# A change to a kernel

A Trainium2 kernel in raw Bass. Each change is traced through the code before it is run; then its result is given, and at the end why.

## The inputs

From the reference program:

~~~python
kernel_name = 'mk_sandwich_d1_jaxref_r8_baf5f8'
~~~

The reference program's inputs, by name, type and shape:

~~~text
L0_attn_x: float32 [4, 1024, 128]
L0_attn_w_qkv: float32 [384, 128]
L0_attn_w_out: float32 [128, 128]
L0_attn_sorf_signs: float32 [16, 4, 3, 64]
L0_attn_sorf_scales: float32 [16, 4, 64]
L0_ffn_gate_w: float32 [8, 128]
L0_ffn_gate_b: float32 [8]
L0_ffn_w1: float32 [8, 128, 512]
L0_ffn_b1: float32 [8, 512]
L0_ffn_w2: float32 [8, 512, 128]
L0_ffn_b2: float32 [8, 128]
~~~

## The kernel

This version passes the check below. Parts that the changes do not touch are left out, as marked.

~~~python
from contextlib import ExitStack
import numpy as np
import concourse.bass as bass
from concourse import mybir
F32 = mybir.dt.float32
F16 = mybir.dt.float16
I32 = mybir.dt.int32
U32 = mybir.dt.uint32
ALU = mybir.AluOpType
ACT = mybir.ActivationFunctionType
AX = mybir.AxisListType
P = 128
NC, L, E = 4, 1024, 128
NT = L // P
CH = 4
NH, D, M = 16, 8, 32
HG = P // M
NG = NH // HG
W = HG * (D + 1)
SP_ = 64
HALF = D // 2
GH = HG * HALF
SLOTS = 4
NX, HID = 8, 512
HC = HID // P
N = NC * L
TT = N // P
NB = (2 * N + NX * (P - 1)) // P
LN_EPS = 1e-5
DEN_EPS = 1e-6
# ... lines 31 to 39 stand in the diff
Y_SCALE = 1.0 / (X_SCALE * W1_SCALE * W2_SCALE)
UN = 8
LISTS = 24, 16, NB - 40
FIRST = 0, LISTS[0]
ROUNDS = -(-NB // UN)
HEAD = 5 * UN
def bc(ap, axis, n):
    shape = list(ap.shape)
    shape.insert(axis, n)
    return ap.unsqueeze(axis).to_broadcast(shape)
def tile(t, at):
    return t[:, at, :].rearrange("p o e -> p (o e)")
def rounds(engine, step, end, before=None, enter=None):
# ... lines 53 to 71 left out
def landed(b, i):
    return (b - i) * (16 // UN) + 16
def scattered(b, i):
    return (b - i) * (16 // UN)
def sandwich_kernel(nc, x, wqk, wv, wo, sgn1, sgn2, sgn3, scl, gate_w, gate_b, w1, b1, w2, b2,
                    had, hadp, hmask, smask, cost, sint, out):
# ... lines 78 to 84 stand in the diff
            return ctx.enter_context(nc.sbuf_tensor(name, shape, dt))
        def sem(name):
            return ctx.enter_context(nc.semaphore(name))
        bank = [ctx.enter_context(nc.psum_tensor(f"bank{i}", [P, 512], F32)) for i in range(8)]
        T_BANK, V_BANK, Z_BANK, S_BANK = bank[0], bank[1], bank[2], bank[3]
        QK_BANK, PHI_BANK = bank[4:6], bank[6:8]
        RT_BANK = V_BANK, QK_BANK[0], V_BANK, QK_BANK[1]
        ident, ident16 = sb("ident", [P, P]), sb("ident16", [P, P], F16)
        wqk_sb, wv_sb, wo_sb = sb("wqk_sb", [P, 2 * E]), sb("wv_sb", [P, E]), sb("wo_sb", [P, E])
        wo_mean = sb("wo_mean", [P, 2])
# ... lines 95 to 108 stand in the diff
        qphi = sb("qphi", [P, NG, L])
        early = qphi[:, :, :].rearrange("p g l -> p (g l)")
        scl_sb = early[:, 0:NH * M]
        u3 = early[0:SP_, 512:1024].rearrange("p (g s h x) -> p g s h x", g=NG, s=SLOTS, h=2)
# ... lines 113 to 119 stand in the diff
        rc, rs_ = rope_sb[:, 0:2, :], rope_sb[:, 2:4, :]
        rot = sb("rot", [P, 2, 512])
        rot4 = sb("rot4", [P, NT, 2, NG, SLOTS, 2 * GH], F16)
# ... lines 123 to 127 left out
        qT, kT = sb("qT", [P, NG, L], F16), sb("kT", [P, NG, L], F16)
        kphi = sb("kphi", [P, NT, NH * M])
        s_sb = sb("s_sb", [P, NG * (NG + 1) * W])
        den = sb("den", [P, 2, 4, 2, NH])
# ... lines 132 to 140 stand in the diff
        b2_high = att[0:SP_, 0:CH, :].rearrange("p t e -> p (t e)").bitcast(F16)
        b1_two = x2T[0:NX, 0, :]
# ... lines 143 to 154 left out
        tie, seg = sb("tie", [P, NX]), sb("seg", [P, NX])
# ... lines 156 to 163 stand in the diff
        used = sb("used", [1, len(LISTS) + 1, NX])
        base, dbase = sb("base", [1, NX + 1]), sb("dbase", [1, NX])
        ones8 = sb("ones8", [1, NX])
        segs = sb("segs", [1, NX + 1])
# ... lines 168 to 179 stand in the diff
        at = WA + WB
        hid = taken[:, at:at + 2 * HID].bitcast(F16).rearrange("p (q s f) -> p q s f", q=2, s=2)
        at += 2 * HID
        xgT = taken[:, at:at + 2 * P].bitcast(F16).rearrange("p (q s t) -> p q s t", q=2, s=2)
        xg = rope_sb[:, :, :].rearrange("p a f -> p (a f)")[:, 0:UN * RW].rearrange("p (i w) -> p i w", i=UN)
        y_sb = rot[:, :, :].rearrange("p a f -> p (a f)").rearrange("p (i e) -> p i e", i=UN)
        XG_BANK, H_BANK, Y_BANK = bank[4], bank[5:7], bank[7]
        y_all = wt[:, :, :].rearrange("p x f -> p (x f)").bitcast(F32)[:, 0:2 * TT * E]\
            .rearrange("p (t k e) -> p t k e", t=TT, k=2)
# ... lines 189 to 195 stand in the diff
            "ln1_var", "ln1_rstd", "xn_ready", "xt_done", "xt_copied", "qk_done", "v_done", "rope_read",
            "rh_ready", "rl_ready", "rot_ready", "sq_done", "nrm_ready", "e_ready", "v_copied", "vext_ready",
            "rt_done", "rt_copied", "pk_done", "ek_done", "s_done", "s_ready", "pq_done", "eq_done",
# ... lines 199 to 205 stand in the diff
            "f_var", "f_rstd", "f_bias", "f_norm", "o_ready", "o_st")}
        S = type("Sems", (), s)
        block = ctx.enter_context(nc.Block())
        LAST = NC - 1
        @block.sync
        def _(sp):
            sp.dma_start(x_sb[:, 0:NT, :], x_d[:, 0:NT, :]).then_inc(S.x_first, 16)
            sp.dma_start(wqk_sb[:, :], wqk).then_inc(S.ld_proj, 16)
            sp.dma_start(wv_sb[:, :], wv).then_inc(S.ld_proj, 16)
            for dst, src in ((had_sb[:, :], had), (hadp_sb[:, :], hadp), (s2_sb[:, :], sgn2),
                             (s3_sb[:, :], sgn3), (s1_sb[:, :], sgn1.to_broadcast([SP_, P])),
                             (hm_sb[:, :], hmask), (scl_sb[:, :], scl.to_broadcast([P, NH * M]))):
                sp.dma_start(dst, src).then_inc(S.ld_set, 16)
            sp.dma_start(cos_sb[:, :, :], cost).then_inc(S.ld_cos, 16)
            sp.dma_start(sin_sb[:, :, :, :], sint).then_inc(S.ld_sin, 16)
            sp.dma_start(x_sb[:, NT:, :], x_d[:, NT:, :]).then_inc(S.x_rest, 16)
            for dst, src in ((wo_sb[:, :], wo), (sm_sb[:, :], smask), (gw_sb[:, :], gate_w),
                             (gb_sb[:, :], gate_b.to_broadcast([P, NX]))):
                sp.dma_start(dst, src).then_inc(S.ld_gate, 16)
            for half in range(2):
                sp.dma_start(b2_two[32 * half:32 * half + 1, :],
# ... lines 227 to 256 stand in the diff
            def load_block(n, i):
                if isinstance(n, int) and n in FIRST:
                    list_of(FIRST.index(n))
                at = slice(n, n + 1) if isinstance(n, int) else bass.ds(n, 1)
                _, (first,) = nc.values_load_multi_w_load_instructions(
                    row_i[0:1, at], engines=(sp.engine,), min_val=0, max_val=NX * SEG + PAD - P)
                if not (isinstance(n, int) and n < UN):
                    sp.wait_ge(s[f"s_land{i}"], scattered(n, i))
                sp.dma_start(xg[:, i, :], xs_d[bass.ds(first, P), :]).then_inc(s[f"g_land{i}"], 16)
            rounds(sp, load_block, NB, enter=lambda: list_of(2))
            for i in range(UN):
                sp.wait_ge(s[f"s_land{i}"], 16 * ((NB - i + UN - 1) // UN))
# ... lines 269 to 272 left out
            for k in range(CHUNKS):
                sp.wait_ge(S.o_ready, k + 1)
                sp.dma_start(out_d[:, CH * k:CH * k + CH, :], x_sb[:, CH * k:CH * k + CH, :]).then_inc(S.o_st, 16)
            sp.wait_ge(S.o_st, 16 * CHUNKS)
        @block.gpsimd
        def _(pool):
            own = [0]
            def settle(ins):
                ins.then_inc(S.pool_own, 1)
                own[0] += 1
                pool.wait_ge(S.pool_own, own[0])
            settle(pool.memset(ident[:, :], 0.0))
# ... lines 285 to 300 stand in the diff
                pool.memset(word_i[:, :], 0)
# ... lines 302 to 312 left out
                pool.affine_select(out=tri16[:, :], in_=tri16[:, :], compare_op=ALU.is_gt, fill=0.0,
                                   base=0, pattern=[[1, P]], channel_multiplier=-1)
                pool.iota(dst_tab[:, :], [[1, 2 * TT]], base=0, channel_multiplier=2 * TT)
                for t, pattern, b in ((tie, [[-1, NX]], NX), (seg, [[SEG, NX]], 0), (segs, [[SEG, NX + 1]], 0),
                                      (iota_b, [[1, UN * ROUNDS]], 0)):
# ... lines 318 to 323 stand in the diff
                    pool.wait_ge(S.rl_ready, 4 * c + p - 1)
                for h in range(2):
                    src = slice(h * E // 2, h * E // 2 + E // 2)
                    ins = pool.tensor_tensor(
# ... lines 328 to 333 left out
            def rot_low(c, p):
                pool.wait_ge(S.rh_ready, 4 * c + p + 1)
                parts = rot4[:, 2 * p:2 * p + 2, :, :, :, :].rearrange("p t a g s x -> p (t a g) s x")
                pool.tensor_tensor(parts[:, :, 1, :], rot[:, p % 2, :].rearrange("p (b x) -> p b x", x=2 * GH),
                                   parts[:, :, 0, :], ALU.subtract).then_inc(S.rl_ready, 1)
            def scale_v(c, h):
# ... lines 340 to 342 left out
                pool.tensor_tensor(
# ... lines 344 to 346 left out
                    ALU.mult).then_inc(S.vext_ready, 1)
            def send_row(c, t, k):
                h = t // CH
                if t % CH == 0 and k == 0:
# ... lines 351 to 357 stand in the diff
            def send_rows(c, t):
# ... lines 359 to 364 stand in the diff
                if c == -1:
# ... lines 366 to 371 stand in the diff
                        send_rows(c - 2, t)
                if nxt:
# ... lines 374 to 382 left out
                    scale_v(c + 1, 1)
# ... lines 384 to 394 stand in the diff
                    send_row(LAST, (n - 18) // 2, n % 2)
                pool.wait_ge(S.y_ready, n + 1)
# ... lines 397 to 403 stand in the diff
                    in_=y_sb[:, i, :], in_offset=None).then_inc(s[f"s_land{i}"], 16)
            rounds(pool, send_block, NB)
            def add_x2(k):
# ... lines 407 to 436 stand in the diff
                    act.wait_ge((S.rows_out0, S.rows_out1)[h], 16 * 2 * CH * c)
                act.activation(pay16[:, h, :, :, 0:P - 1, 0], bc(xn2[:, h, :, 0:P - 1], 2, 2), ACT.Copy,
                               scale=X_SCALE).then_inc(S.pay_high, 1)
            def gate_exp(c):
                act.wait_ge(S.sm_sub, c + 1)
# ... lines 442 to 450 stand in the diff
                act.activation(b1_half[:, 0:HID], b1_two, ACT.Copy, scale=W1_SCALE).then_inc(S.b1_first, 1)
                act.wait_ge(S.wb_zero, 1)
                act.activation(wt[0:1, :, WA + 2 * HID:], b2_two[0:1, :].rearrange("p (x o) -> p x o", x=NX),
                               ACT.Copy, scale=W2_SCALE).then_inc(S.b2_first, 1)
            def features_k(c, t):
                act.wait_ge(S.pk_done, NT * c + t + 1)
                act.activation(kphi[:, t, :], PHI_BANK[t % 2][:, :], ACT.Exp).then_inc(S.ek_done, 1)
            def features_q(c, j):
                act.wait_ge(S.pq_done, 2 * NG * c + j + 1)
                h, g = j // NG, j % NG
                act.activation(qphi[:, g, 512 * h:512 * h + 512], PHI_BANK[j % 2][:, :],
                               ACT.Exp).then_inc(S.eq_done, 1)
# ... lines 463 to 472 left out
            def factors(c, h):
# ... lines 474 to 478 left out
                act.activation(ek[:, ts, :], nrm[:, ts, 1, :], ACT.Exp, scale=-0.5).then_inc(S.e_ready, 1)
# ... lines 480 to 493 left out
            def step(c, prev, cur, nxt):
                if cur:
                    features_k(c, 0)
                    copy_rot(c, 0, 1)
                    features_k(c, 1)
# ... lines 499 to 507 stand in the diff
                    features_k(c, 3)
                    copy_rot(c, 3, 1)
                if c >= 2:
                    row_high(c - 2, 1)
# ... lines 512 to 520 stand in the diff
                    copy(V_BANK[:, :], xT[:, 0:512], S.xt_done, 2 * c + 3, S.xt_copied)
                    copy(T_BANK[:, :], xT[:, 512:1024], S.xt_done, 2 * c + 4, S.xt_copied)
                if cur:
# ... lines 524 to 541 left out
                if nxt:
                    copy_v(c + 1, 1)
                if cur:
# ... lines 545 to 552 stand in the diff
                    square(c + 1, 1)
# ... lines 554 to 582 left out
                if prev:
# ... lines 584 to 590 stand in the diff
                step(c, c >= 1, c >= 0, c < NC - 1)
            def ending(n):
# ... lines 593 to 606 stand in the diff
                    gate_exp(LAST)
                elif n == 17:
# ... lines 609 to 611 left out
            def block_step(n, i):
                fixed = isinstance(n, int)
                if fixed:
                    ending(n)
                if not (fixed and n >= NB):
                    act.wait_ge(S.xg_done, n + 1)
                    act.activation(xgT[:, i % 2, :, :],
                                   XG_BANK[:, P * (i % 2):P * (i % 2) + P].bitcast(F16)
                                   .rearrange("p (t two) -> p two t", two=2), ACT.Copy).then_inc(S.xg_copied, 1)
# ... lines 621 to 624 left out
                if not (fixed and n < 2):
                    k = (i - 2) % UN
                    act.wait_ge(S.y_done, n - 1)
                    if not (fixed and n < UN + 2):
                        act.wait_ge(s[f"s_land{k}"], scattered(n - 2, k))
# ... lines 630 to 649 stand in the diff
            pe.wait_ge(S.pool_const, 1)
            def transposes(dst, tiles, done):
                for i, src in enumerate(tiles):
                    ins = pe.transpose(dst[:, P * i:P * i + P], src, ident[:, :])
                ins.then_inc(done, 1)
# ... lines 655 to 672 left out
            def rot_transposes(c, p, q):
                dst = RT_BANK[p][:, :].bitcast(F16)
                for g in range(NG):
                    for t in range(2):
                        at = 2 * P * g + P * t
# ... lines 678 to 751 left out
            def rank(c):
                dst = T_BANK if c < LAST - 1 else S_BANK
                at = 0 if c < LAST - 1 else 256
# ... lines 755 to 901 left out
            def hidden(b, q):
                pe.wait_ge(S.xg_copied, b + 1)
                pe.wait_ge(S.w1_ready, b + 1)
                for c in range(HC):
                    dst = H_BANK[q][:, P * c:P * c + P]
# ... lines 907 to 911 left out
            def output(b, q):
# ... lines 913 to 916 left out
                dst = Y_BANK[:, P * q:P * q + P]
# ... lines 918 to 925 left out
            def block_step(n, i):
                fixed = isinstance(n, int)
# ... lines 928 to 935 left out
            pe.wait_ge(S.nu_read, 4 * NC)
            pe.wait_ge(S.route_const, 1)
            rounds(pe, block_step, NB + 2)
        @block.vector
        def _(dve):
            done = [0]
            def mark(ins):
                ins.then_inc(S.dve_done, 1)
                done[0] += 1
            def settle():
                dve.wait_ge(S.dve_done, done[0])
# ... lines 947 to 959 stand in the diff
                                            ALU.subtract, ALU.mult)
                ins.then_inc(finished, 1)
            def x_tiles(c, h):
                return [x_sb[:, NT * c + CH * h + t, :] for t in range(CH)]
            def rope(c, p):
# ... lines 965 to 971 left out
                for h in range(2):
                    dst, src = (b.rearrange("p (t a h f) -> p t a h f", t=2, a=2, h=2)[:, :, :, k]
                                for b, k in ((rs_[:, p % 2, :], h), (qk[:, :], 1 - h)))
                    ins = dve.tensor_tensor(dst, src, bc(sin_sb[:, 2 * p:2 * p + 2, h, :], 2, 2), ALU.mult)
# ... lines 976 to 982 left out
            def mask_sums(c):
                dve.wait_ge(S.s_done, c + 1)
                dve.tensor_tensor(s_sb[:, :].rearrange("p (g w) -> p g w", g=NG)[:, :, 0:W],
                                  S_BANK[:, 0:NG * W].rearrange("p (g w) -> p g w", g=NG),
                                  bc(sm_sb[:, :], 1, NG), ALU.mult).then_inc(S.s_ready, 1)
            def divide(c, n):
# ... lines 989 to 998 left out
                dve.tensor_tensor(
                    att[:, 2 * n:2 * n + 2, :].rearrange("p t (h d) -> p (t h) d", d=D),
                    nu.rearrange("p t h d -> p (t h) d")[:, :, 0:D],
# ... lines 1002 to 1008 stand in the diff
                    ins = dve.scalar_tensor_tensor(out=dst, in0=src[:, E * t:E * t + E], scalar=zr[:, h, t:t + 1],
                                                   in1=dst, op0=ALU.mult, op1=ALU.add)
# ... lines 1011 to 1017 stand in the diff
                    dve.wait_ge(S.pay_low, 2 * c + h - 1)
                normalise([xn2[:, h, t, :] for t in range(CH)], x_tiles(c, h), ymv, yr, h, S.xn2_ready)
            def row_low(c, h):
                dve.wait_ge(S.pay_high, 2 * c + h + 1)
                for k in range(2):
                    ins = dve.scalar_tensor_tensor(out=pay16[:, h, :, k, 0:P - 1, 1], in0=xn2[:, h, :, 0:P - 1],
# ... lines 1024 to 1026 left out
            def read_logits(c, h):
                dve.wait_ge(S.lg_done, 2 * c + h + 1)
                ins = dve.tensor_tensor(logit[:, NX * CH * h:NX * CH * h + NX * CH].rearrange("p (t e) -> p t e", e=NX),
# ... lines 1030 to 1040 left out
            def select(c):
                dve.wait_ge(S.lg_read, 2 * c + 2)
                if c == 0:
                    dve.wait_ge(S.route_const, 1)
# ... lines 1045 to 1053 left out
                dve.tensor_tensor(ex[:, NT * NX:], best[:, 1, :], best[:, 0, :], ALU.subtract).then_inc(S.sm_sub, 1)
                dve.wait_ge(S.masks, c + 1)
                dve.tensor_tensor(prior[:, c + 1, :], prior[:, c, :], part[:, :], ALU.add).then_inc(S.prior_set, 1)
            def place(c):
                src, at = (T_BANK, 0) if c < LAST - 1 else (S_BANK, 256)
# ... lines 1059 to 1064 stand in the diff
                        dve.wait_ge(q, 16 * 2 * CH * c)
            def set_slots(c):
                settle()
# ... lines 1068 to 1070 left out
                dve.tensor_copy(slot_u[:, :, :], slots[:, :, :]).then_inc(S.slots_set, 1)
            def set_gates(c):
# ... lines 1073 to 1080 left out
                dve.tensor_copy(pay[:, :, :, :, P].bitcast(I32),
                                dst_tab[:, 2 * NT * c:2 * NT * c + 2 * NT].rearrange("p (h t k) -> p h t k", h=2, k=2))\
                    .then_inc(S.meta_set, 1)
            def list_blocks(k):
                last = k == len(LISTS) - 1
                first, count = sum(LISTS[:k]), LISTS[k] if not last else UN * ROUNDS - sum(LISTS[:k])
# ... lines 1087 to 1094 stand in the diff
                link(dve.tensor_copy(nblk_i[:, :], src))
                link(dve.tensor_scalar(nblk_i[:, :], nblk_i[:, :], 7, None, ALU.arith_shift_right))
                link(dve.tensor_copy(have, nblk_i[:, :]))
                link(dve.tensor_tensor(left, have, used[:, k, :], ALU.subtract))
                link(dve.tensor_tensor_scan(upto, ones8[:, :], left, 0.0, ALU.mult, ALU.add))
                end = ends[:, 0, :]
# ... lines 1101 to 1105 left out
                link(dve.scalar_tensor_tensor(out=base[:, :], in0=ends[:, 1, :], scalar=float(P), in1=segs[:, :],
                                              op0=ALU.mult, op1=ALU.add))
# ... lines 1108 to 1135 stand in the diff
                    low_weights(e - 1)
                if e < NX:
                    centre_weights(e)
            def step(c, prev, cur, nxt):
                if prev:
# ... lines 1141 to 1147 stand in the diff
                    place(c - 2)
                if nxt:
                    dve.wait_ge(S.ln1_rstd, c + 2)
# ... lines 1151 to 1214 left out
            dve.memset(wt[:, :, WA + 2 * HID:], 0.0).then_inc(S.wb_zero, 1)
# ... lines 1216 to 1222 stand in the diff
            dve.wait_ge(S.ld_set, 7 * 16)
            link(dve.tensor_tensor(u1[:, :], hadp_sb[:, :], s1_sb[:, :], ALU.mult))
            def by_head(ap):
                return ap.rearrange("k (s h i) -> k s h i", s=2, i=HALF)
            for a in range(2):
                ins = dve.tensor_tensor(by_head(u2[:, :])[:, a], by_head(u1[:, :])[:, a],
                                        bc(s2_sb[:, :], 2, HALF), ALU.mult)
            ins.then_inc(S.u_ready, 1)
            dve.wait_ge(S.ld_cos, 16)
            dve.wait_ge(S.ld_sin, 16)
# ... lines 1233 to 1235 left out
            for a in range(2):
                for slot in range(SLOTS):
                    ins = dve.tensor_tensor(
# ... lines 1239 to 1275 left out
            def round_words(m):
                at = m // UN
                for k in range(2):
                    _, (value,) = nc.values_load_multi_w_load_instructions(
                        word_i[0:1, at + k:at + k + 1] if isinstance(m, int) else word_i[0:1, bass.ds(at + k, 1)],
                        engines=(dve.engine,), min_val=0, max_val=NX ** UN - 1)
# ... lines 1282 to 1329 left out
            def block_step(n, i):
# ... lines 1331 to 1333 left out
                dve.scalar_tensor_tensor(out=hid[:, i % 2, 1, :], in0=H_BANK[i % 2][:, :], scalar=0.0,
                                         in1=hid[:, i % 2, 0, :], op0=ALU.max, op1=ALU.subtract).then_inc(S.low_ready, 1)
# ... lines 1336 to 1338 left out
            dve.wait_ge(S.listed, 1)
# ... lines 1340 to 1345 left out
            def combine(k):
                q = k % 2
                dve.wait_ge(s[f"y_ld{k}"], 16)
                ts = slice(CH * k, CH * k + CH)
# ... lines 1350 to 1356 stand in the diff
                dve.scalar_tensor_tensor(out=zb[:, q, :], in0=zmv[:, q, :, 0], scalar=-1.0, in1=zr[:, q, :],
                                         op0=ALU.mult, op1=ALU.mult).then_inc(S.f_bias, 1)
# ... lines 1359 to 1363 left out
def _constants():
# ... lines 1365 to 1368 left out
    half, head, i = rows // (P // 2), rows // HALF % NH, rows % HALF
# ... lines 1370 to 1376 left out
    def tiles(a):
# ... lines 1378 to 1403 left out
~~~

## The check

Each version is built for the chip and then run in the instruction-level simulator with its race detector on. The run must end, and the outputs must be finite and agree with the reference within bounds. A version can fail by a data race, a semaphore race, a deadlock, NaN or inf, wrong values, a read of memory that it has not written, or a refusal by the build. The simulator fills memory that was never written with NaN and refuses most reads of bytes that still belong to an earlier tile.

## Change 1, to the kernel above

~~~diff
--- before.py
+++ after.py
@@ -31,9 +31,8 @@
 CHUNKS = TT // CH
 FAR = 1e30
 RW = P + 2
-SEG = N
+SEG = N + P
 PAD = 1024
-WIN = 2 * P
 WA = 2 * HID
 WB = 2 * HID + E
 X_SCALE, W1_SCALE, W2_SCALE = 4.0, 16.0, 32.0
@@ -78,7 +77,7 @@
     x_d = x.rearrange("(t p) e -> p t e", p=P)
     out_d = out.rearrange("(t p) e -> p t e", p=P)
     xs_d = nc.dram_tensor("token_rows", (NX * SEG + PAD, RW), F32, kind="Internal").ap()
-    y_d = nc.dram_tensor("y_rows", (2 * N + NX * WIN + PAD, E), F32, kind="Internal").ap()
+    y_d = nc.dram_tensor("y_rows", (2 * N + P, E), F32, kind="Internal").ap()
     y_v = y_d[0:2 * N, :].rearrange("(p r) e -> p r e", p=P)
     with ExitStack() as ctx:
         def sb(name, shape, dt=F32):
@@ -95,14 +94,14 @@
         gw_sb, gb_sb = sb("gw_sb", [P, NX]), sb("gb_sb", [P, NX])
         cos_sb, sin_sb = sb("cos_sb", [P, NT, HALF]), sb("sin_sb", [P, NT, 2, E // 2])
         sorf = sb("sorf", [P, NG, HG * M], F16)
-        eps_sb = sb("eps_sb", [P, 1])
+        mhalf = sb("mhalf", [P, 2, CH])
         carrier = sb("carrier", [P, 2])
         sm_sb = sb("sm_sb", [P, W])
         had_sb, hadp_sb = sb("had_sb", [SP_, SP_]), sb("hadp_sb", [SP_, P])
         s1_sb, s2_sb, s3_sb = sb("s1_sb", [SP_, P]), sb("s2_sb", [SP_, NH]), sb("s3_sb", [SP_, NH])
         hm_sb = sb("hm_sb", [P, HG])
         wt = sb("wt", [P, NX, WA + WB], F16)
-        stage = sb("stage", [P, 3, HID])
+        stage = sb("stage", [P, 2, 3, HID])
         sel = sb("sel", [P, P], F16)
         x_sb = sb("x_sb", [P, TT, E])
         eq_all = sb("eq_all", [P, TT, NH])
@@ -113,7 +112,7 @@
         u1, u2 = early[0:SP_, 1024:1024 + P], early[0:SP_, 1024 + P:1024 + 2 * P]
         t3 = early[:, 1024 + 2 * P:1024 + 3 * P].rearrange("p (g m) -> p g m", g=NG)
         bst, mv = sb("bst", [P, 2, CH, 6]), sb("mv", [P, 2, CH, 2])
-        rstd, rlog = sb("rstd", [P, 2, CH]), sb("rlog", [P, 2, CH])
+        vpe, rstd = sb("vpe", [P, 2, CH]), sb("rstd", [P, 2, CH])
         xn = sb("xn", [P, NT, E])
         xT = sb("xT", [P, L])
         rope_sb = sb("rope_sb", [P, 4, 512])
@@ -132,9 +131,9 @@
         att = sb("att", [P, NT, E])
         attT = sb("attT", [P, 2, 512])
         zst, zmv = sb("zst", [P, 2, CH, 6]), sb("zmv", [P, 2, CH, 2])
-        zr, zlog = sb("zr", [P, 2, CH]), sb("zlog", [P, 2, CH])
+        zvp, zr = sb("zvp", [P, 2, CH]), sb("zr", [P, 2, CH])
         yst, ymv = sb("yst", [P, 2, CH, 6]), sb("ymv", [P, 2, CH, 2])
-        yr, ylog = sb("yr", [P, 2, CH]), sb("ylog", [P, 2, CH])
+        yvp, yr = sb("yvp", [P, 2, CH]), sb("yr", [P, 2, CH])
         xn2 = sb("xn2", [P, 2, CH, E])
         x2T = sb("x2T", [P, 2, 512])
         b2_two = attT[0:SP_, :, :].rearrange("p a f -> p (a f)")
@@ -156,8 +155,7 @@
         dst_tab = sb("dst_tab", [P, 2 * TT], I32)
         pay = sb("pay", [P, 2, CH, 2, RW])
         pay16 = pay[:, :, :, :, 0:P].bitcast(F16).rearrange("p h t k (d two) -> p h t k d two", two=2)
-        blank = sb("blank", [P, NX, 2, RW])
-        blank_end = sb("blank_end", [P, PAD // P, 2])
+        blank = sb("blank", [P, RW])
         nblk = sb("nblk", [1, 6, NX])
         nblk_i = sb("nblk_i", [1, NX], I32)
         ends = sb("ends", [1, 2, NX + 1])
@@ -168,12 +166,10 @@
         iota_b = sb("iota_b", [1, UN * ROUNDS])
         pow8, word_f = sb("pow8", [1, UN]), sb("word_f", [1, ROUNDS])
         row_i, word_i = sb("row_i", [1, UN * ROUNDS], I32), sb("word_i", [1, ROUNDS + 1], I32)
-        spare = blank[0:1, :, :, :].rearrange("p x r w -> p (x r w)")
-        reach = spare[:, 0:UN * ROUNDS * NX].rearrange("p (b x) -> p b x", x=NX)
-        at = UN * ROUNDS * NX
-        row_f = spare[:, at:at + 2 * UN * ROUNDS].rearrange("p (k b) -> p k b", k=2)
-        at += 2 * UN * ROUNDS
-        eb_f = spare[:, at:at + UN * ROUNDS]
+        most = UN * ROUNDS - sum(LISTS[:2])
+        reach = sb("reach", [1, most, NX])
+        row_f, eb_f = sb("row_f", [1, 2, most]), sb("eb_f", [1, most])
+        cut_i = sb("cut_i", [1, NX], I32)
         taken = kphi[:, :, :].rearrange("p t f -> p (t f)")
         w1c = taken[:, 0:WA].bitcast(F16).rearrange("p (q f) -> p q f", q=2)
         w2c = taken[:, WA:WA + WB].bitcast(F16).rearrange("p (q f) -> p q f", q=2)
@@ -189,7 +185,7 @@
         zb = yr
         s = {k: sem(k) for k in (
             "x_first", "x_rest", "ld_set", "ld_proj", "ld_cos", "ld_sin", "ld_gate", "ld_b", "ld_w",
-            "pool_const", "pool_own", "act_own", "dve_done", "slot_zero", "route_const", "blank_set", "blanked",
+            "pool_const", "pool_own", "dve_done", "slot_zero", "route_const", "blank_set", "blanked",
             "wb_zero", "wo_centred", "b2_first", "b2_second", "b1_first", "b1_second", "b_placed",
             "w_sub", "w_high", "w_low", "sel_set",
             "t2_done", "t3_done", "u_ready", "sorf_ready",
@@ -199,7 +195,7 @@
             "nu_done", "nu_read", "at_done", "at_copied", "z_done", "z_read", "z_var",
             "z_rstd", "y_var", "y_rstd", "xn2_ready", "pay_high", "pay_low",
             "x2t_done", "x2t_copied", "lg_done", "lg_read", "masks", "sm_sub", "sm_exp", "prior_set",
-            "ranked", "rank_read", "counted", "slots_set", "meta_set", "rows_out0", "rows_out1", "listed",
+            "ranked", "rank_read", "counted", "slots_set", "meta_set", "rows_out0", "rows_out1", "listed", "cut_set",
             *(f"{k}_land{i}" for k in "gs" for i in range(UN)),
             "xg_done", "xg_copied", "w1_ready", "w2_ready", "h_done", "high_ready", "low_ready", "y_done", "y_ready",
             "carried", *(f"y_ld{k}" for k in range(CHUNKS)),
@@ -227,30 +223,31 @@
                              b2.rearrange("x o -> (x o)").unsqueeze(0)).then_inc(S.ld_b, 16)
             sp.dma_start(b1_two, b1).then_inc(S.ld_b, 16)
             def load_weights(e):
-                if e:
-                    sp.wait_ge(S.w_low, e)
-                sp.dma_start(stage[:, 0, :], w1[e, :, :]).then_inc(S.ld_w, 16)
-                sp.dma_start(stage[:, 1, :], w1[e, P - 1:P, :].to_broadcast([P, HID])).then_inc(S.ld_w, 16)
-                sp.dma_start(stage[:, 2, :].rearrange("p (c o) -> p c o", c=HC),
+                if e >= 2:
+                    sp.wait_ge(S.w_low, e - 1)
+                sp.dma_start(stage[:, e % 2, 0, :], w1[e, :, :]).then_inc(S.ld_w, 16)
+                sp.dma_start(stage[:, e % 2, 1, :], w1[e, P - 1:P, :].to_broadcast([P, HID])).then_inc(S.ld_w, 16)
+                sp.dma_start(stage[:, e % 2, 2, :].rearrange("p (c o) -> p c o", c=HC),
                              w2[e, :, :].rearrange("(c p) o -> p c o", p=P)).then_inc(S.ld_w, 16)
-            def blank_rows(e):
-                sp.dma_start(xs_d[SEG * e:SEG * e + SEG, :].rearrange("(c p r) w -> p c r w", p=P, r=2),
-                             bc(blank[:, e, :, :], 1, SEG // WIN)).then_inc(S.blanked, 16)
-            load_weights(0)
+            def blank_ends():
+                sp.wait_ge(S.cut_set, 1)
+                for e in range(NX):
+                    _, (cut,) = nc.values_load_multi_w_load_instructions(
+                        cut_i[0:1, e:e + 1], engines=(sp.engine,), min_val=0, max_val=NX * SEG - P)
+                    sp.dma_start(xs_d[bass.ds(cut, P), :], blank[:, :]).then_inc(S.blanked, 16)
+                sp.wait_ge(S.blanked, 16 * (NX + 1))
+            for e in range(NX):
+                load_weights(e)
             sp.wait_ge(S.blank_set, 1)
-            for e in range(NX):
-                blank_rows(e)
-                if e:
-                    load_weights(e)
-            end = xs_d[NX * SEG:, :].rearrange("(p r) w -> p r w", p=P)
-            sp.dma_start(end[:, :, 0:P], bc(blank[:, 0, 0, 0:P], 1, PAD // P)).then_inc(S.blanked, 16)
-            with nc.allow_non_contiguous_dma(reason="two words of a row"):
-                sp.dma_start(end[:, :, P:RW], blank_end[:, :, :]).then_inc(S.blanked, 16)
+            sp.dma_start(xs_d[NX * SEG:, :].rearrange("(r p) w -> p r w", p=P), bc(blank[:, :], 1, PAD // P))\
+                .then_inc(S.blanked, 16)
             sp.wait_ge(S.w_low, NX)
             sp.wait_ge(S.b1_second, 1)
             for e in range(NX):
                 sp.dma_start(wt[P - 1:P, e, 0:WA], b1_half[e:e + 1, :]).then_inc(S.b_placed, 16)
             def list_of(k):
+                if k == 2:
+                    blank_ends()
                 sp.wait_ge(S.listed, k + 1)
                 for q in (S.rows_out0, S.rows_out1):
                     sp.wait_ge(q, 16 * 2 * CH * (k + 2))
@@ -285,16 +282,14 @@
             settle(pool.affine_select(out=ident[:, :], in_=ident[:, :], compare_op=ALU.not_equal, fill=1.0,
                                       base=0, pattern=[[-1, P]], channel_multiplier=1))
             pool.memset(s_sb[:, :], 0.0)
-            pool.memset(eps_sb[:, :], LN_EPS)
+            pool.memset(mhalf[:, :, :], -0.5)
             pool.tensor_copy(ident16[:, :], ident[:, :]).then_inc(S.pool_const, 1)
             pool.memset(rot4[:, :, :, :, SLOTS - 1, :].rearrange("p t a g x -> p (t a g) x"), 0.0)\
                 .then_inc(S.slot_zero, 1)
             def blank_constants():
-                pool.memset(blank[:, :, :, :], 0.0)
-                settle(pool.memset(blank_end[:, :, :], 0.0))
-                pool.iota(blank[:, :, :, P].bitcast(I32), [[WIN, NX], [1, 2]], base=2 * N, channel_multiplier=2)
-                pool.iota(blank_end[:, :, 0].bitcast(I32), [[1, PAD // P]], base=2 * N + NX * WIN,
-                          channel_multiplier=PAD // P).then_inc(S.blank_set, 1)
+                settle(pool.memset(blank[:, :], 0.0))
+                pool.iota(blank[:, P:P + 1].bitcast(I32), [[1, 1]], base=2 * N, channel_multiplier=1)\
+                    .then_inc(S.blank_set, 1)
             def route_constants():
                 pool.memset(sel[:, :], 0.0)
                 pool.memset(pay[:, :, :, :, P - 1], 0.0)
@@ -318,6 +313,16 @@
                     ins = pool.iota(t[:, :], pattern, base=b, channel_multiplier=0,
                                     allow_small_or_imprecise_dtypes=True)
                 ins.then_inc(S.route_const, 1)
+            def inverse_root(var, dst, have, value, done):
+                pool.wait_ge(have, value)
+                half = mhalf[:, :, :] if len(var.shape) == 3 else mhalf[:, 0, :]
+                pool.tensor_tensor(dst, var, half, ALU.pow).then_inc(done, 1)
+            def x_root(c):
+                inverse_root(vpe[:, :, :], rstd[:, :, :], S.ln1_var, 2 * c + 2, S.ln1_rstd)
+            def z_root(c, h):
+                inverse_root(zvp[:, h, :], zr[:, h, :], S.z_var, 2 * c + h + 1, S.z_rstd)
+            def y_root(c, h):
+                inverse_root(yvp[:, h, :], yr[:, h, :], S.y_var, 2 * c + h + 1, S.y_rstd)
             def add_rotated(c, p):
                 pool.wait_ge(S.rope_read, 4 * c + p + 1)
                 if 4 * c + p >= 2:
@@ -351,7 +356,6 @@
                     pool.wait_ge(S.slots_set, c + 1)
                     pool.wait_ge(S.meta_set, c + 1)
                     pool.wait_ge(S.pay_low, 2 * c + h + 1)
-                    pool.wait_ge(S.blanked, 16 * (NX + 2))
                 pool.indirect_dma_start(
                     out=xs_d, out_offset=bass.IndirectOffsetOnAxis(ap=slot_u[:, k, t:t + 1], axis=0),
                     in_=pay[:, h, t % CH, k, :], in_offset=None).then_inc((S.rows_out0, S.rows_out1)[h], 16)
@@ -359,6 +363,13 @@
                 for k in range(2):
                     send_row(c, t, k)
             def step(c, prev, cur, nxt):
+                if prev:
+                    z_root(c - 1, 0)
+                if cur and nxt:
+                    x_root(c + 1)
+                if prev:
+                    y_root(c - 1, 0)
+                    z_root(c - 1, 1)
                 if nxt:
                     add_rotated(c + 1, 0)
                     add_rotated(c + 1, 1)
@@ -366,6 +377,9 @@
                     route_constants()
                 if nxt:
                     rot_low(c + 1, 0)
+                if prev:
+                    y_root(c - 1, 1)
+                if nxt:
                     rot_low(c + 1, 1)
                 if c >= 2:
                     for t in range(2):
@@ -384,11 +398,19 @@
                 if c >= 2:
                     for t in range(4, 8):
                         send_rows(c - 2, t)
+            x_root(0)
             blank_constants()
             for c in range(-1, NC):
                 step(c, c >= 1, c >= 0, c < NC - 1)
             def send_block(n, i):
                 fixed = isinstance(n, int)
+                if fixed and n == 0:
+                    z_root(LAST, 0)
+                    z_root(LAST, 1)
+                elif fixed and n == 1:
+                    y_root(LAST, 0)
+                elif fixed and n == 3:
+                    y_root(LAST, 1)
                 if fixed and 1 <= n <= 2 * NT:
                     send_row(LAST - 1, (n - 1) // 2, (n - 1) % 2)
                 if fixed and 18 <= n < 18 + 2 * NT:
@@ -397,7 +419,7 @@
                 if not fixed:
                     pool.wait_ge(S.carried, n - HEAD + 1)
                 if not fixed or n == HEAD - 1:
-                    pool.tensor_tensor(carrier[0:1, 1:2], eps_sb[0:1, :], eps_sb[0:1, :], ALU.add)\
+                    pool.tensor_tensor(carrier[0:1, 1:2], mhalf[0:1, 0, 0:1], mhalf[0:1, 0, 0:1], ALU.add)\
                         .then_inc(S.carried, 1)
                 pool.indirect_dma_start(
                     out=y_d, out_offset=bass.IndirectOffsetOnAxis(ap=xg[:, i, P:P + 1].bitcast(U32), axis=0),
@@ -407,30 +429,18 @@
                 pool.wait_ge(S.f_norm, k + 1)
                 ts = slice(CH * k, CH * k + CH)
                 pool.tensor_tensor(x_sb[:, ts, :], x_sb[:, ts, :], y_all[:, ts, 1, :], ALU.add).then_inc(S.o_ready, 1)
+            def final_root(k):
+                inverse_root(zvp[:, k % 2, :], zr[:, k % 2, :], S.f_var, k + 1, S.f_rstd)
+            final_root(0)
             for k in range(CHUNKS):
+                if k + 1 < CHUNKS:
+                    final_root(k + 1)
                 add_x2(k)
         @block.scalar
         def _(act):
-            own = [0]
             def copy(src, dst, have, value, done):
                 act.wait_ge(have, value)
                 act.activation(dst, src, ACT.Copy).then_inc(done, 1)
-            def inverse_root(var, log, dst, done, before):
-                if before > 0:
-                    act.wait_ge(done, before)
-                act.activation(log, var, ACT.Ln, bias=eps_sb[:, :]).then_inc(S.act_own, 1)
-                own[0] += 1
-                act.wait_ge(S.act_own, own[0])
-                act.activation(dst, log, ACT.Exp, scale=-0.5).then_inc(done, 1)
-            def x_root(c):
-                act.wait_ge(S.ln1_var, 2 * c + 2)
-                inverse_root(mv[:, :, :, 1], rlog[:, :, :], rstd[:, :, :], S.ln1_rstd, c)
-            def z_root(c, h):
-                act.wait_ge(S.z_var, 2 * c + h + 1)
-                inverse_root(zmv[:, h, :, 1], zlog[:, h, :], zr[:, h, :], S.z_rstd, 2 * c + h - 1)
-            def y_root(c, h):
-                act.wait_ge(S.y_var, 2 * c + h + 1)
-                inverse_root(ymv[:, h, :, 1], ylog[:, h, :], yr[:, h, :], S.y_rstd, 2 * c + h - 1)
             def row_high(c, h):
                 act.wait_ge(S.xn2_ready, 2 * c + h + 1)
                 if c:
@@ -442,9 +452,9 @@
                 act.activation(ex[:, :], ex[:, :], ACT.Exp).then_inc(S.sm_exp, 1)
             def high_weights(e):
                 act.wait_ge(S.ld_w, 48 * (e + 1))
-                act.activation(wt[:, e, WA:WA + HID], stage[:, 2, :], ACT.Copy, scale=W2_SCALE)
+                act.activation(wt[:, e, WA:WA + HID], stage[:, e % 2, 2, :], ACT.Copy, scale=W2_SCALE)
                 act.wait_ge(S.w_sub, e + 1)
-                act.activation(wt[:, e, 0:HID], stage[:, 0, :], ACT.Copy, scale=W1_SCALE).then_inc(S.w_high, 1)
+                act.activation(wt[:, e, 0:HID], stage[:, e % 2, 0, :], ACT.Copy, scale=W1_SCALE).then_inc(S.w_high, 1)
             def high_biases():
                 act.wait_ge(S.ld_b, 48)
                 act.activation(b2_high[32:33, :], b2_two[32:33, :], ACT.Copy, scale=W2_SCALE)
@@ -499,9 +509,6 @@
                     copy_rot(c, 1, 1)
                 if prev:
                     copy_att(c - 1, 1)
-                    z_root(c - 1, 0)
-                if cur and nxt:
-                    x_root(c + 1)
                 if cur:
                     features_k(c, 2)
                     copy_rot(c, 2, 1)
@@ -512,9 +519,6 @@
                 if cur:
                     features_k(c, 4)
                     features_k(c, 5)
-                if prev:
-                    y_root(c - 1, 0)
-                    z_root(c - 1, 1)
                 if c == 0:
                     high_weights(0)
                 if nxt:
@@ -545,8 +549,6 @@
                     features_q(c, 5)
                     features_q(c, 6)
                     features_q(c, 7)
-                if prev:
-                    y_root(c - 1, 1)
                 if c == 0:
                     high_weights(2)
                 if nxt:
@@ -584,7 +586,6 @@
                     row_high(c - 1, 0)
                     gate_exp(c - 1)
             act.wait_ge(S.pool_const, 1)
-            x_root(0)
             high_biases()
             act.wait_ge(S.slot_zero, 1)
             for c in range(-1, NC):
@@ -593,14 +594,8 @@
                 if n == 0:
                     copy_att(LAST, 1)
                     row_high(LAST - 1, 1)
-                elif n == 1:
-                    z_root(LAST, 0)
-                elif n == 3:
-                    y_root(LAST, 0)
-                    z_root(LAST, 1)
                 elif n == 5:
                     copy_x2(LAST, 0)
-                    y_root(LAST, 1)
                 elif n == 7:
                     copy_x2(LAST, 1)
                 elif n == 11:
@@ -630,20 +625,13 @@
                     act.activation(y_sb[:, k, :], Y_BANK[:, P * (i % 2):P * (i % 2) + P], ACT.Copy,
                                    scale=xg[:, k, P + 1:P + 2]).then_inc(S.y_ready, 1)
             rounds(act, block_step, NB + 2)
-            def final_root(k):
-                act.wait_ge(S.f_var, k + 1)
-                inverse_root(zmv[:, k % 2, :, 1], zlog[:, k % 2, :], zr[:, k % 2, :], S.f_rstd, k - 1)
             def final_normalise(k):
                 act.wait_ge(S.f_bias, k + 1)
                 for t in range(CH):
                     ins = act.activation(y_all[:, CH * k + t, 1, :], y_all[:, CH * k + t, 0, :], ACT.Identity,
                                          scale=zr[:, k % 2, t:t + 1], bias=zb[:, k % 2, t:t + 1])
                 ins.then_inc(S.f_norm, 1)
-            act.wait_ge(S.z_rstd, 2 * NC)
-            final_root(0)
             for k in range(CHUNKS):
-                if k + 1 < CHUNKS:
-                    final_root(k + 1)
                 final_normalise(k)
         @block.tensor
         def _(pe):
@@ -947,13 +935,14 @@
             def link(ins):
                 mark(ins)
                 settle()
-            def statistics(tiles, st, m, h, ready):
+            def statistics(tiles, st, m, v, h, ready):
                 for t, src in enumerate(tiles):
                     ins = dve.bn_stats(st[:, h, t, :], src)
                 link(ins)
                 for t in range(CH):
                     ins = dve.bn_aggr(m[:, h, t, :], st[:, h, t, :])
-                ins.then_inc(ready, 1)
+                link(ins)
+                dve.tensor_scalar(v[:, h, :], m[:, h, :, 1], LN_EPS, None, ALU.add).then_inc(ready, 1)
             def normalise(dst, src, m, r, h, finished):
                 for t in range(CH):
                     ins = dve.tensor_scalar(dst[t], src[t], m[:, h, t, 0:1], r[:, h, t:t + 1],
@@ -1002,7 +991,7 @@
                     bc(d3.rearrange("p t h -> p (t h)"), 2, D), ALU.mult).then_inc(S.nu_read, 1)
             def z_statistics(c, h, src=Z_BANK):
                 dve.wait_ge(S.z_done, 2 * c + h + 1)
-                statistics([src[:, E * t:E * t + E] for t in range(CH)], zst, zmv, h, S.z_var)
+                statistics([src[:, E * t:E * t + E] for t in range(CH)], zst, zmv, zvp, h, S.z_var)
             def add_z(c, h, src=Z_BANK):
                 dve.wait_ge(S.z_rstd, 2 * c + h + 1)
                 for t, dst in enumerate(x_tiles(c, h)):
@@ -1011,7 +1000,7 @@
                 ins.then_inc(S.z_read, 1)
             def y_statistics(c, h):
                 dve.wait_ge(S.z_read, 2 * c + h + 1)
-                statistics(x_tiles(c, h), yst, ymv, h, S.y_var)
+                statistics(x_tiles(c, h), yst, ymv, yvp, h, S.y_var)
             def y_normalise(c, h):
                 dve.wait_ge(S.y_rstd, 2 * c + h + 1)
                 if c:
@@ -1059,6 +1048,10 @@
                 dve.wait_ge(S.counted, c + 1)
                 mark(dve.tensor_tensor(tokens(slot_f[:, :]), tokens(src[:, at:at + NT * NX]), bc(seg[:, :], 1, NT), ALU.add))
                 dve.tensor_copy(nblk[:, 0, :], src[0:1, at + NT * NX:at + NT * NX + NX]).then_inc(S.rank_read, 1)
+                if c == LAST:
+                    dve.wait_ge(S.rank_read, c + 1)
+                    link(dve.tensor_tensor(nblk[:, 5, :], nblk[:, 0, :], segs[:, 0:NX], ALU.add))
+                    dve.tensor_copy(cut_i[:, :], nblk[:, 5, :]).then_inc(S.cut_set, 1)
             def rows_sent(c):
                 if c:
                     for q in (S.rows_out0, S.rows_out1):
@@ -1087,8 +1080,6 @@
                 have, left, upto, prev = (nblk[:, i, :] for i in range(1, 5))
                 src = nblk[:, 0, :]
                 dve.wait_ge(S.rank_read, k + 2)
-                if k == 0:
-                    dve.wait_ge(S.blanked, 16 * (NX + 2))
                 if last:
                     link(dve.tensor_scalar(have, src, float(P - 1), None, ALU.add))
                     src = have
@@ -1108,28 +1099,28 @@
                 dve.tensor_tensor(dbase[:, :], base[:, 1:], base[:, 0:NX], ALU.subtract)
                 at = reach[:, 0:count, :]
                 link(dve.tensor_tensor(at, bc(iota_b[:, 0:count], 2, NX), bc(end[:, 1:], 1, count), ALU.is_ge))
-                link(dve.tensor_reduce(eb_f[:, first:first + count], at, AX.X, ALU.add))
-                dve.scalar_tensor_tensor(out=eb_f[:, first:first + count].rearrange("p (r k) -> p r k", k=UN),
-                                         in0=eb_f[:, first:first + count].rearrange("p (r k) -> p r k", k=UN),
+                link(dve.tensor_reduce(eb_f[:, 0:count], at, AX.X, ALU.add))
+                dve.scalar_tensor_tensor(out=eb_f[:, 0:count].rearrange("p (r k) -> p r k", k=UN),
+                                         in0=eb_f[:, 0:count].rearrange("p (r k) -> p r k", k=UN),
                                          scalar=float(NX - 1), in1=bc(pow8[:, :], 1, count // UN),
                                          op0=ALU.min, op1=ALU.mult)
                 link(dve.tensor_tensor(at, at, bc(dbase[:, :], 1, count), ALU.mult))
                 f, r = slice(first, first + count), slice(first // UN, (first + count) // UN)
-                dve.tensor_reduce(word_f[:, r], eb_f[:, f].rearrange("p (r k) -> p r k", k=UN), AX.X, ALU.add)
-                link(dve.tensor_reduce(row_f[:, 0, f], at, AX.X, ALU.add))
+                dve.tensor_reduce(word_f[:, r], eb_f[:, 0:count].rearrange("p (r k) -> p r k", k=UN), AX.X, ALU.add)
+                link(dve.tensor_reduce(row_f[:, 0, 0:count], at, AX.X, ALU.add))
                 dve.tensor_copy(word_i[:, r], word_f[:, r])
-                link(dve.scalar_tensor_tensor(out=row_f[:, 1, f], in0=iota_b[:, 0:count], scalar=float(P),
-                                              in1=row_f[:, 0, f], op0=ALU.mult, op1=ALU.add))
-                link(dve.tensor_scalar(row_f[:, 0, f], row_f[:, 1, f], base[:, 0:1], None, ALU.add))
-                dve.tensor_copy(row_i[:, f], row_f[:, 0, f]).then_inc(S.listed, 1)
+                link(dve.scalar_tensor_tensor(out=row_f[:, 1, 0:count], in0=iota_b[:, 0:count], scalar=float(P),
+                                              in1=row_f[:, 0, 0:count], op0=ALU.mult, op1=ALU.add))
+                link(dve.tensor_scalar(row_f[:, 0, 0:count], row_f[:, 1, 0:count], base[:, 0:1], None, ALU.add))
+                dve.tensor_copy(row_i[:, f], row_f[:, 0, 0:count]).then_inc(S.listed, 1)
             def centre_weights(e):
                 dve.wait_ge(S.ld_w, 48 * (e + 1))
-                dve.tensor_tensor(stage[:, 0, :], stage[:, 0, :], stage[:, 1, :], ALU.subtract).then_inc(S.w_sub, 1)
+                dve.tensor_tensor(stage[:, e % 2, 0, :], stage[:, e % 2, 0, :], stage[:, e % 2, 1, :], ALU.subtract).then_inc(S.w_sub, 1)
             def low_weights(e):
                 dve.wait_ge(S.w_high, e + 1)
-                dve.scalar_tensor_tensor(out=wt[:, e, HID:WA], in0=stage[:, 0, :], scalar=W1_SCALE, in1=wt[:, e, 0:HID],
+                dve.scalar_tensor_tensor(out=wt[:, e, HID:WA], in0=stage[:, e % 2, 0, :], scalar=W1_SCALE, in1=wt[:, e, 0:HID],
                                          op0=ALU.mult, op1=ALU.subtract)
-                dve.scalar_tensor_tensor(out=wt[:, e, WA + HID:WA + 2 * HID], in0=stage[:, 2, :], scalar=W2_SCALE,
+                dve.scalar_tensor_tensor(out=wt[:, e, WA + HID:WA + 2 * HID], in0=stage[:, e % 2, 2, :], scalar=W2_SCALE,
                                          in1=wt[:, e, WA:WA + HID], op0=ALU.mult, op1=ALU.subtract).then_inc(S.w_low, 1)
             def weights(e):
                 if e:
@@ -1141,7 +1132,7 @@
                     z_statistics(c - 1, 0)
                 if nxt:
                     for h in range(2):
-                        statistics(x_tiles(c + 1, h), bst, mv, h, S.ln1_var)
+                        statistics(x_tiles(c + 1, h), bst, mv, vpe, h, S.ln1_var)
                 if prev:
                     add_z(c - 1, 0)
                 if c >= 2:
@@ -1216,7 +1207,7 @@
             dve.wait_ge(S.pool_const, 1)
             dve.wait_ge(S.x_first, 16)
             for h in range(2):
-                statistics(x_tiles(0, h), bst, mv, h, S.ln1_var)
+                statistics(x_tiles(0, h), bst, mv, vpe, h, S.ln1_var)
             dve.wait_ge(S.ln1_rstd, 1)
             for h in range(2):
                 normalise([xn[:, CH * h + t, :] for t in range(CH)], x_tiles(0, h), mv, rstd, h, S.xn_ready)
@@ -1350,7 +1341,7 @@
                 link(dve.tensor_tensor(y_all[:, ts, 0, :], y_all[:, ts, 0, :], y_all[:, ts, 1, :], ALU.add))
                 if k >= 2:
                     dve.wait_ge(S.f_norm, k - 1)
-                statistics([y_all[:, CH * k + t, 0, :] for t in range(CH)], zst, zmv, q, S.f_var)
+                statistics([y_all[:, CH * k + t, 0, :] for t in range(CH)], zst, zmv, zvp, q, S.f_var)
             def final_bias(k):
                 q = k % 2
                 dve.wait_ge(S.f_rstd, k + 1)
~~~

### Trace

1. The diff in order.
- Constants: `SEG = N + P`; `WIN` is gone; `y_d` shrinks to 2N+P rows.
- `eps_sb` becomes `mhalf`. `stage` grows to `[P, 2, 3, HID]`. `rlog`, `zlog`, `ylog` become `vpe`, `zvp`, `yvp`.
- `blank` is one `[P, RW]` tile. `reach`, `row_f`, `eb_f` and `cut_i` get their own tensors.
- Semaphores: `act_own` is removed, `cut_set` is added.
- SP: `load_weights` waits only from e = 2 and uses `stage[:, e % 2]`. All eight loads stand in one loop. The pad is blanked early, and `blank_ends` runs before list 2.
- Pool: `inverse_root` with `ALU.pow`, the x, z, y and final roots, and no `blanked` wait.
- Scalar: the roots are removed, and stage is indexed by parity.
- Vector: `statistics` adds the epsilon, `place` makes the cuts, the lists use local indices, and weights use parity.

2. Row geometry. N = 4096, P = 128, SEG = 4224. A cut is `SEG*e + count`, at most 4224e + 4096, and 128 rows from there end at the segment's end. For e = 7 the cut is at most 33664 = NX*SEG - P, which is the declared bound. NB = (8192 + 1016)//128 = 71. At least 64 blocks hold tokens, so at most 7 blocks fall in the pad, and PAD holds 8. The ranges close.

3. Do early lists read rows not yet blanked? Lists 0 and 1 shift counts right by 7, so they name full blocks only. After two chunks, 4096 rows give at least (4096 - 1016)/128, that is 24 whole blocks. After three, (6144 - 1016)/128 gives 40. These match `LISTS`. List 2 follows `blank_ends`, which waits for 16*(NX+1) = 144, that is one pad DMA plus eight ends. Every increment is needed for that total, so no subset can meet it.

4. `cut_i`. `place(LAST)` waits for `rank_read` 4, adds `segs`, links, and then writes `cut_i` with `cut_set`. SP waits for `cut_set` before its loads. The sum is an exact small integer in fp32. Whether nblk row 5 has another user stands in left-out lines, but the printed list code takes rows 0 to 4.

5. List scratch. `most` = 72 - 40 = 32 covers counts 24, 16 and 32. `row_i` and `word_i` keep global positions, while `eb_f` and `row_f` start at zero. The slices agree in length.

6. Weight loads, by hand. SP issues e = 0: three DMAs into `stage[:, 0]`, each adding 16 to `ld_w`. Then e = 1: `if e >= 2` is false, so three more DMAs into `stage[:, 1]` add 16 each to the same `ld_w` with no wait between. At e = 2 SP waits for `w_low` 1. Memory reuse is sound: slot 0 is rewritten only after `low_weights(0)`, its last reader.

7. Does the count still identify e = 0? Vector has `dve.wait_ge(S.ld_w, 48 * (e + 1))`, so 48 for e = 0. Scalar's `high_weights(0)` waits for the same 48. Six DMAs that can add 96 may be in flight by then. Two increments from e = 0 and one from e = 1 make 48 while a load of `stage[:, 0]` is unfinished. Partial engine increments can mix as well. The same SP queue does not order them: the Trainium skill's DMA page says completion is not FIFO per issuing engine, and that two DMAs in flight sharing one semaphore can satisfy a wait before the first has landed.

8. Could something else hold back load 1? In the old code, `if e: sp.wait_ge(S.w_low, e)` kept load 1 behind the readers of load 0, which made 48 a complete total. Now nothing stands between the loads. The `blank_set` wait comes after the whole loop. The preceding `ld_set` or `ld_b` loads do not concern `ld_w`. The fault repeats at the middle trip: load 3 is issued after `w_low` 2, while load 2 may still be unfinished. `ld_w` has been shown only to be at least 96 by then, and the wait for 144 can be met from loads 2 and 3 together. At the last trip, e = 7 waits for 384, the total of all 24 DMAs, and that one is complete. So the waits at e = 0 to 6 are ambiguous.

9. Does this also make a data race? `centre_weights(0)` reads and writes `stage[:, 0, 0, :]` and reads `stage[:, 0, 1, :]`. If the 48 is made partly by load 1, that access is unordered with load 0's writes. The root is the wait that different increments can meet.

10. Dump rows. Blank rows carry 2N + p, and `y_d` has exactly 2N + P rows, so they stay in bounds. Within one gathered block they are distinct. Two pad blocks n and n+1, however, scatter to the same rows 2N to 2N+127, with separate `s_land{i}` semaphores. Pool waits only for `y_ready`, so those writes are unordered. The values are never read through `y_v`, but this is a possible write-write data race, depending on pad blocks or several partial tails in flight. It comes much later than the weight loads.

11. Pool roots. `zvp[:, h, :]` pairs with `mhalf[:, 0, :]` at `[P, CH]`, and `vpe` with the full `[P, 2, CH]`. All are in SBUF, so no PSUM operand reaches GpSimd. Pool's `pool_const` increment follows the `mhalf` memset, and Vector waits for it. A pool core reads the same partitions it wrote. The Trainium skill does not say whether pow is accepted there.

12. Deadlock over pool order. At n = 0, pool takes both z roots of LAST before its first scatter. Blocks below 8 load without a scatter, and Scalar asks for `s_land` only from step 10. Vector's ending order is left out, so it is not guessed at. The final roots alternate: `final_root(k+2)` comes after `add_x2(k)`, which waited for `f_norm` k+1, so `zr` is not overwritten under its reader.

13. Weighing. The shared `ld_w` count is met first, at e = 0. It exists by structure, since two triples are in flight with partial-total waits. The dump-row overlap is second and depends on the routing. A semaphore race at the weight loads is the forecast, with a data race on `stage` or on `y_d` the nearest alternative.

Verdict before the run: it fails with a semaphore race (chance of passing: 10 in 100).

### Result

The version failed with a semaphore race.

~~~text
SemaphoreRace: DVE (I-6534) waits for semaphore $108 ld_w >= 48, which can be met by SP (I-72) (incremented it to 16), SP (I-73) (incremented it to 32), SP (I-74) (incremented it to 48) and also by SP (I-75) (incremented it to 64), SP (I-76) (incremented it to 80), SP (I-77) (incremented it to 96): on hardware the wait may pass after either.
~~~

## Trying a fix

Step 7 found it: of the message's six SP increments, I-72 to I-74 are `load_weights(0)` and I-75 to I-77 `load_weights(1)`, and DVE's 48 fits either triple. The repair here gives each `stage` half its own count; the old wait for `w_low` before load 1 would undo the double buffering.

~~~diff
--- before.py
+++ after.py
@@ -185,5 +185,5 @@
         zb = yr
         s = {k: sem(k) for k in (
-            "x_first", "x_rest", "ld_set", "ld_proj", "ld_cos", "ld_sin", "ld_gate", "ld_b", "ld_w",
+            "x_first", "x_rest", "ld_set", "ld_proj", "ld_cos", "ld_sin", "ld_gate", "ld_b", "ld_w0", "ld_w1",
             "pool_const", "pool_own", "dve_done", "slot_zero", "route_const", "blank_set", "blanked",
             "wb_zero", "wo_centred", "b2_first", "b2_second", "b1_first", "b1_second", "b_placed",
@@ -226,8 +226,9 @@
                 if e >= 2:
                     sp.wait_ge(S.w_low, e - 1)
-                sp.dma_start(stage[:, e % 2, 0, :], w1[e, :, :]).then_inc(S.ld_w, 16)
-                sp.dma_start(stage[:, e % 2, 1, :], w1[e, P - 1:P, :].to_broadcast([P, HID])).then_inc(S.ld_w, 16)
+                loaded = s[f"ld_w{e % 2}"]
+                sp.dma_start(stage[:, e % 2, 0, :], w1[e, :, :]).then_inc(loaded, 16)
+                sp.dma_start(stage[:, e % 2, 1, :], w1[e, P - 1:P, :].to_broadcast([P, HID])).then_inc(loaded, 16)
                 sp.dma_start(stage[:, e % 2, 2, :].rearrange("p (c o) -> p c o", c=HC),
-                             w2[e, :, :].rearrange("(c p) o -> p c o", p=P)).then_inc(S.ld_w, 16)
+                             w2[e, :, :].rearrange("(c p) o -> p c o", p=P)).then_inc(loaded, 16)
             def blank_ends():
                 sp.wait_ge(S.cut_set, 1)
@@ -452,5 +453,5 @@
                 act.activation(ex[:, :], ex[:, :], ACT.Exp).then_inc(S.sm_exp, 1)
             def high_weights(e):
-                act.wait_ge(S.ld_w, 48 * (e + 1))
+                act.wait_ge(s[f"ld_w{e % 2}"], 48 * (e // 2 + 1))
                 act.activation(wt[:, e, WA:WA + HID], stage[:, e % 2, 2, :], ACT.Copy, scale=W2_SCALE)
                 act.wait_ge(S.w_sub, e + 1)
@@ -1115,5 +1116,5 @@
                 dve.tensor_copy(row_i[:, f], row_f[:, 0, 0:count]).then_inc(S.listed, 1)
             def centre_weights(e):
-                dve.wait_ge(S.ld_w, 48 * (e + 1))
+                dve.wait_ge(s[f"ld_w{e % 2}"], 48 * (e // 2 + 1))
                 dve.tensor_tensor(stage[:, e % 2, 0, :], stage[:, e % 2, 0, :], stage[:, e % 2, 1, :], ALU.subtract).then_inc(S.w_sub, 1)
             def low_weights(e):
~~~

Each parity now counts 48, 96, 144, 192. Load e + 2 is issued after `w_low` reaches e + 1, which follows both engines' waits for load e, so each wait has one set of increments. One semaphore is added in all. The main risk is the fault of step 10: partial tails of several experts scatter to the same dump rows of `y_d`, which the first race may have hidden. A left-out use of `ld_w` would fail the build. Chance of passing: 57 in 100.

The patched version failed with a data race.

~~~text
RaceCondition: Single-core race (core 0)
WRITE(y_rows) without proper synchronization with prior op WRITE(y_rows) that updates s_land0 to 96, but this WRITE only waited on s_land0 >= 80. Both are SDMA packets (numbered per (queue, engine) ring, over the whole run, in the order their producers registered them): prior is packet #104 on SWDGE queue 0 (qPoolDynamic) engine 5; current is packet #105 on SWDGE queue 0 (qPoolDynamic) engine 8: different SDMA engines of one queue, and nothing but a waited semaphore orders packets across engines. Remedy: wait the earlier DMA's semaphore before issuing the later one, or keep every packet of one [cut]
[cut]
~~~

### A second try, on top of the first

The `ld_w` race is gone and the hidden fault of step 10 shows; the message is cut. Two scatters write the same rows of `y_rows`: the earlier brings `s_land0` to 96, which is the sixth scatter of slot 0, block 40, while the later waited only for 80. The change gives every blank row 2N + p, through `iota(..., base=2 * N, channel_multiplier=1)` and a `y_d` of 2N + P rows. All `NX` segment ends and `PAD // P` pad blocks therefore name the same 128 rows, and scatters of eight slots can be in flight. Each end and pad block needs its own rows, which waits between scatters would supply only by serialising them. A small table of words, `P * k + p` past 2N, keeps the single blank tile and the short blanking.

~~~diff
--- before.py
+++ after.py
@@ -78,5 +78,5 @@
     out_d = out.rearrange("(t p) e -> p t e", p=P)
     xs_d = nc.dram_tensor("token_rows", (NX * SEG + PAD, RW), F32, kind="Internal").ap()
-    y_d = nc.dram_tensor("y_rows", (2 * N + P, E), F32, kind="Internal").ap()
+    y_d = nc.dram_tensor("y_rows", (2 * N + NX * P + PAD, E), F32, kind="Internal").ap()
     y_v = y_d[0:2 * N, :].rearrange("(p r) e -> p r e", p=P)
     with ExitStack() as ctx:
@@ -156,5 +156,6 @@
         pay = sb("pay", [P, 2, CH, 2, RW])
         pay16 = pay[:, :, :, :, 0:P].bitcast(F16).rearrange("p h t k (d two) -> p h t k d two", two=2)
-        blank = sb("blank", [P, RW])
+        blank = sb("blank", [P, P])
+        dump = sb("dump", [P, NX + PAD // P, 2])
         nblk = sb("nblk", [1, 6, NX])
         nblk_i = sb("nblk_i", [1, NX], I32)
@@ -236,11 +237,15 @@
                     _, (cut,) = nc.values_load_multi_w_load_instructions(
                         cut_i[0:1, e:e + 1], engines=(sp.engine,), min_val=0, max_val=NX * SEG - P)
-                    sp.dma_start(xs_d[bass.ds(cut, P), :], blank[:, :]).then_inc(S.blanked, 16)
-                sp.wait_ge(S.blanked, 16 * (NX + 1))
+                    sp.dma_start(xs_d[bass.ds(cut, P), 0:P], blank[:, :]).then_inc(S.blanked, 16)
+                    with nc.allow_non_contiguous_dma(reason="two words of a row"):
+                        sp.dma_start(xs_d[bass.ds(cut, P), P:RW], dump[:, e, :]).then_inc(S.blanked, 16)
+                sp.wait_ge(S.blanked, 16 * (2 * NX + 2))
             for e in range(NX):
                 load_weights(e)
             sp.wait_ge(S.blank_set, 1)
-            sp.dma_start(xs_d[NX * SEG:, :].rearrange("(r p) w -> p r w", p=P), bc(blank[:, :], 1, PAD // P))\
-                .then_inc(S.blanked, 16)
+            end = xs_d[NX * SEG:, :].rearrange("(r p) w -> p r w", p=P)
+            sp.dma_start(end[:, :, 0:P], bc(blank[:, :], 1, PAD // P)).then_inc(S.blanked, 16)
+            with nc.allow_non_contiguous_dma(reason="two words of a row"):
+                sp.dma_start(end[:, :, P:RW], dump[:, NX:, :]).then_inc(S.blanked, 16)
             sp.wait_ge(S.w_low, NX)
             sp.wait_ge(S.b1_second, 1)
@@ -289,6 +294,7 @@
                 .then_inc(S.slot_zero, 1)
             def blank_constants():
-                settle(pool.memset(blank[:, :], 0.0))
-                pool.iota(blank[:, P:P + 1].bitcast(I32), [[1, 1]], base=2 * N, channel_multiplier=1)\
+                pool.memset(blank[:, :], 0.0)
+                settle(pool.memset(dump[:, :, :], 0.0))
+                pool.iota(dump[:, :, 0].bitcast(I32), [[P, NX + PAD // P]], base=2 * N, channel_multiplier=1)\
                     .then_inc(S.blank_set, 1)
             def route_constants():
~~~

Sixteen groups of 128 rows give every blank row its own target, up to 2N + 2047, inside the enlarged `y_d`. A segment is gathered at most to its first block end past the count, so each blank row is scattered at most once. The count of `blanked` becomes 18 DMAs, all needed. `dump` takes 128 bytes per partition, less than the change freed on the printed lines. Risks: a left-out use of `blank`, or the slice of columns beside `bass.ds`. Chance of passing: 80 in 100.

The patched version passed the check.

The pass bears out both causes: the parity semaphores ended the `ld_w` race, and separate dump rows ended the one on `y_rows`. The patch cures both, though it was not run on a chip. Double buffering, the Pool roots and the short segment ends stay. Given up are the 2N + P size of `y_d` and the single DMA for each segment end and for the pad. The second try's hunks were tested only together.

## Why change 1 failed

The deciding rule is in the Trainium skill's DMA page: DMAs in flight that share a semaphore can satisfy a wait before the earlier one has landed, and one queue does not order completions. Before the change the guard `if e: sp.wait_ge(S.w_low, e)` kept each load behind the readers of the one before. On a chip `stage[:, 0]` could be read before its weights arrived.

The second fault has its own rule: two DMAs that write the same bytes need the first one shown complete before the second is issued, here by a wait or an explicit drain on Pool, since sharing a queue does not order their writes. Unread bytes are no exception for the check. Before the change no wait was needed there, because `WIN` gave each segment its own 256 dump rows and `blank_end` numbered the pad rows apart. `y_v` ends at row 2N, so on a chip that overlap would leave the output unharmed.

The trace in hindsight. The forecast was right. Step 7 decided it, and step 8 correctly extended it to the waits for e = 0 to 6. The second fault, named in step 10, was real: the check stopped at `ld_w` first, and once that was mended it reported two unordered writes of `y_rows`. Step 13 ranked it second and made it depend on the routing, and that was too weak. By the counts of steps 2 and 3, at least seven of the 31 blocks of the last list are partial tails or pad blocks under any routing. Two of them therefore always stand fewer than eight blocks apart, and both scatter to row 2N. The routing only sets which blocks meet. Steps 4 and 12 leaned on left-out lines for other users of `nblk` and for Vector's ending; the patched version keeps both as they were and passed. It also keeps `ALU.pow` on Pool, so the build and the simulator accept what step 11 left in doubt.

To carry over. When a wait between two loads is relaxed for double buffering, check the completion semaphore as well as the buffer slots: if two DMA groups can now be in flight on it, a partial total no longer names the earlier group. When a scratch target is shrunk, check also that writes in flight together still go to different bytes, even where nobody reads them.
